# A change to a kernel

A Trainium2 kernel in raw Bass. Each change is traced through the code before it is run; then its result is given, and at the end why.

## The inputs

From the reference program:

~~~python
kernel_name = 'mk_recurrent_d4_jaxref_r8_c0a422'
~~~

The reference program's inputs, by name, type and shape:

~~~text
L0_attn_hidden_states: float32 [2, 1024, 128]
L0_attn_w_q: float32 [32, 128]
L0_attn_w_k: float32 [32, 128]
L0_attn_w_v: float32 [32, 128]
L0_attn_w_o: float32 [128, 32]
L0_attn_gate: float32 [1]
L0_attn_memory: float32 [32, 32]
L0_attn_memory_norm: float32 [32]
L0_ffn_cond: float32 [4, 512, 64]
L0_ffn_mask: float32 [4, 512]
L0_ffn_W_shared: float32 [128, 128]
L0_ffn_W_expert: float32 [128, 128]
L0_ffn_W_gate: float32 [128, 7]
L0_ffn_bias: float32 [128]
L1_attn_W_in: float32 [128, 512]
L1_attn_b_in: float32 [512]
L1_attn_W_xp: float32 [256, 64]
L1_attn_b_xp: float32 [64]
L1_attn_W_dt: float32 [256, 128]
L1_attn_b_dt: float32 [128]
L1_attn_W_out: float32 [256, 128]
L1_attn_b_out: float32 [128]
L1_attn_A_log: float32 [64]
L1_attn_D: float32 [128]
L1_ffn_norm_weight: float32 [128]
L1_ffn_router_w: float32 [8, 128]
L1_ffn_sw1: float32 [128, 512]
L1_ffn_sb1: float32 [512]
L1_ffn_sw2: float32 [512, 128]
L1_ffn_sb2: float32 [128]
L1_ffn_ew1: float32 [8, 128, 512]
L1_ffn_eb1: float32 [8, 512]
L1_ffn_ew2: float32 [8, 512, 128]
L1_ffn_eb2: float32 [8, 128]
L2_attn_w_G: float32 [8, 4, 128]
L2_attn_b_G: float32 [8, 4]
L2_attn_w_K: float32 [8, 64, 128]
L2_attn_w_V: float32 [8, 64, 128]
L2_attn_w_Q: float32 [8, 64, 128]
L2_attn_w_O: float32 [512, 128]
L2_attn_init_K_rec: float32 [4, 32, 64]
L2_attn_init_V_rec: float32 [4, 32, 64]
L2_ffn_W_r: float32 [128, 128]
L2_ffn_W_k: float32 [128, 128]
L2_ffn_W_v: float32 [128, 128]
L2_ffn_mu_r: float32 [128]
L2_ffn_mu_k: float32 [128]
L3_attn_w_qkv: float32 [192, 128]
L3_attn_w_out: float32 [128, 64]
L3_attn_b_out: float32 [128]
L3_ffn_router_w: float32 [16, 128]
L3_ffn_router_bias: float32 [16]
L3_ffn_up_proj: float32 [16, 128, 64]
L3_ffn_gate_proj: float32 [16, 128, 64]
L3_ffn_down_proj: float32 [16, 64, 128]
L3_ffn_sh_gate: float32 [128, 128]
L3_ffn_sh_up: float32 [128, 128]
L3_ffn_sh_down: float32 [128, 128]
~~~

## The kernel

This version passes the check below. Parts that the changes do not touch are left out, as marked.

~~~python
from contextlib import ExitStack
import numpy as np
import concourse.bass as bass
from concourse import mybir
ALU = mybir.AluOpType
ACT = mybir.ActivationFunctionType
AX = mybir.AxisListType
F32 = mybir.dt.float32
BF16 = mybir.dt.bfloat16
U32 = mybir.dt.uint32
B, T, D = 2, 1024, 128
P = 128
GT = 512
G = T // GT
CT = 128
C = GT // CT
# ... lines 17 to 33 left out
NH, NE, L, DK = 8, 4, 32, 64
NB = T // L
GB = GT // L
MB = GB // 2
# ... lines 38 to 88 left out
    at, out = 0, {}
# ... lines 90 to 95 left out
        self.sem, self.batch, self.count, self.reached = sem, batch, 0, reached
    def step(self, *milestone, by=1):
        self.count += by
        if milestone:
            self.reached[(self.batch,) + milestone] = (self.sem.name, self.count)
        return self.sem, by
class Names:
    def __init__(self, table, now):
        self.table, self.now = table, now
# ... lines 105 to 108 left out
def four_layers(nc, known, x_in, cf, cb, p0, s0, p1, b1, s1, eb2, ew1, ew2, p2, bg, p3, wout3, out):
    everything = {}
    with ExitStack() as ctx:
# ... lines 112 to 150 left out
        W2, W3 = packed(w2t, PACK2), packed(w3t, PACK3)
        const = sb("const", [P, columns(CONST)[1]])
        constb = sb("constb", [P, columns(CONSTB)[1]], BF16)
        K, KB = packed(const, CONST), packed(constb, CONSTB)
        ident = K["ident"]
# ... lines 156 to 265 left out
        prob = take([3, 4, L * NE])
        raw = take([3, 4, P])
        pt0 = take([2, 4, P])
        yt = take([4, GT])
        smx = take([4, 12])
# ... lines 271 to 334 left out
        def cs(c):
            return slice(c * CT, (c + 1) * CT)
# ... lines 337 to 346 left out
        with nc.Block() as block:
# ... lines 348 to 420 left out
            def _(pe):
# ... lines 422 to 424 left out
                def at(*m):
                    return at_of(now[1], *m)
                def step(*m):
                    growing.discard((now[1],) + m)
                    return prog["tensor", now[0], now[1]].step(*m)
                def fresh(ring, *job):
                    while True:
                        i = rings[ring][turn[ring] % 4]
                        turn[ring] += 1
                        if owner.get(i) not in growing:
                            break
                    emptied(i)
                    owner[i] = (now[1],) + job
                    if job[0] in ("ff", "s", "o3", "eo") or job[0:2] == ("xc", 1):
                        growing.add(owner[i])
                    reached[job + ("bank",)] = i
                    return bank[i]
# ... lines 442 to 453 left out
                def mm(o, lhsT, rhs, start=True, stop=True):
                    return nc.tensor.matmul(o, lhsT, rhs, start=start, stop=stop, skip_group_check=True)
                def norm(l, g):
                    if l:
                        pe.wait_ge(*at("x", l, g))
                    mm(fresh("slow", "xc", l, g)[:], center[:], xs[:, now[1], gs(g)]).then_inc(*step("xc", l, g))
# ... lines 460 to 464 left out
                def layer0(g):
# ... lines 466 to 519 left out
                    mm(o[:], S0_all["wo"], comb0_all[:, n]).then_inc(*step("s", 0, g))
# ... lines 521 to 546 left out
                def shared(g):
                    for js in ((0, 1), (2, 3)):
                        for j in js:
                            mm(fresh("quick", "h1", g, j)[:], W1["sw1"][:, cs(j)], nm[:, gs(g)]).then_inc(*step("h1", g, j))
# ... lines 551 to 557 left out
                def combined():
                    pe.wait_ge(*at("cmb1"))
                    for g in range(G):
                        o = fresh("quick", "cbt", g)
                        for c in range(C):
                            i = nc.tensor.transpose(o[0:E1, cs(c)], cmb1[:, now[1], g * C + c], ident[:])
                        i.then_inc(*step("cbt", g))
                    yield
                def mamba(g):
                    for js in ((0, 1), (2, 3)):
                        pe.wait_ge(*at("xn", 1, g))
                        for j in js:
                            mm(fresh("quick", "xr", g, j)[:], W1["win"][:, cs(j)], xn[1][:, gs(g)]).then_inc(
# ... lines 571 to 573 left out
                    o = fresh("slow", "dt", g)
                    for j in range(2):
                        i = mm(o[:], W1["wdt"][:, cs(j)], xi[:, j, gs(g)], start=j == 0, stop=j == 1)
# ... lines 577 to 592 left out
                    for j in range(2):
                        i = mm(o[:], W1["wout"][:, cs(j)], xi[:, j, gs(g)], start=j == 0, stop=j == 1)
                    i.then_inc(*step("wo1", g))
                def tail():
                    yield
                    for g in range(G):
                        pe.wait_ge(*at("acc", g))
                        o = fresh("slow", "rt", g)
                        for c in range(C):
                            i = nc.tensor.transpose(o[:, cs(c)], acc[:, g * C + c], ident[:])
# ... lines 603 to 617 left out
                def expert_blocks():
                    def turned(q):
                        o = fresh("slow", "tr1", q)
                        pe.wait_ge(rows_in_sem[q % 2], 16 * (q // 2 + 1))
                        for k in range(len(blocks_of(q))):
                            i = nc.tensor.transpose(o[:, cs(k)], rows_in[:, q % 2, k], ident[:])
                        i.then_inc(*step("tr1", q))
                    def first(k):
# ... lines 626 to 629 left out
                        for half in range(2):
                            o = fresh("quick", "hb", k, half)
                            for j in (2 * half, 2 * half + 1):
                                i = mm(o[:, cs(j % 2)], ring1[:, k % 4, cs(j)], cols_in[:, q % 2, cs(n)])
                            i.then_inc(*step("hb", k, half))
                    def second(k):
                        q, n = group(k), k % NBLK % SB
                        if n == 0:
                            eo[0] = fresh("slow", "eo", q)
# ... lines 639 to 642 left out
                        for half in range(2):
                            pe.wait_ge(*at("hidb", k, half))
                            for j in (2 * half, 2 * half + 1):
                                i = mm(eo[0][:, cs(n)], hidb[:, k % 3, j], w_ew2[:, bass.ds(e + j * P, P)],
# ... lines 647 to 663 left out
                def gates(g):
                    ring = "slow" if g else "quick"
# ... lines 666 to 668 left out
                    for c in range(C):
                        i = mm(o[:, c * 32:(c + 1) * 32], xn[2][:, gs(g)][:, cs(c)], W2["wg"])
                    i.then_inc(*step("gt", g))
                def layer2_rec(g):
                    xg = xn[2][:, gs(g)]
                    def queries(n):
                        o = fresh_pair("q2", g, n)
                        for k in range(2):
                            i = mm(o[k][:], W2["wq"][:, cs(2 * n + k)], xg)
                        i.then_inc(*step("q2", g, n))
                    def sums_turned():
                        o = fresh("slow", "gst", g)
                        pe.wait_ge(*at("sum3", g))
                        nc.tensor.transpose(o[0:3 * C * NE].bitcast(BF16)[:, 0:P], sum3[:].rearrange("p a k -> p (a k)"),
                                            identb[:]).then_inc(*step("gst", g))
                    def decays(c):
                        o = fresh("slow", "ga", g, c)
                        if c == 0:
                            pe.wait_ge(*at("sum_t", g))
                        for e in range(NE):
                            k = c * NE + e
                            i = mm(o[:, cs(e)], sel_p[:, k // 2, k % 2 * H3:k % 2 * H3 + 1].to_broadcast([3 * C * NE, P]),
                                   sum_t[:])
                        i.then_inc(*step("ga", g, c))
                    def spread():
                        o = fresh("slow", "g2", g)
                        growing.add((now[1], "g2", g))
                        pe.wait_ge(*at("gsum", g))
                        for blk in range(4):
                            for j in range(4):
                                i = mm(o[L * j:L * (j + 1), 0:128].rearrange(
                                    "p (a c b e) -> p b c a e", a=2, c=C, b=4)[:, blk], ident[:, L * blk:L * (blk + 1)],
                                       gtm[:, :, j::4])
                        i.then_inc(*prog["tensor", now[0], now[1]].step("g2", g))
                    def products(c):
                        o = fresh_pair("kv2", g, c)
                        for blk in range(4):
                            t = slice((4 * c + blk) * L, (4 * c + blk + 1) * L)
                            cols = slice((blk % 2) * 256, (blk % 2) * 256 + 256)
                            for j in range(4):
                                i = mm(o[blk // 2][L * j:L * (j + 1), cols], xg[:, t],
                                       W2["wkv"].rearrange("p (a j d) -> p j a d", a=2, j=4)[:, j])
                        i.then_inc(*step("kv2", g, c))
                    def states_of(c):
                        o = fresh("slow", "gkv", g, c)
# ... lines 714 to 716 left out
                        for blk in range(4):
                            n = 4 * c + blk
                            for a in range(2):
                                i = mm(o[:, cs(blk)], kvs[:, n % 8, a],
                                       mix[:, c % 2, a, blk].rearrange("p e t -> p (e t)"), start=a == 0, stop=a == 1)
                        i.then_inc(*step("gkv", g, c))
                    def values_of(c):
                        o = fresh("slow", "vt", g, c)
                        pe.wait_ge(*at("rec", g, c))
                        blocks = blocks_in(g, c)
                        for k, blk in enumerate(blocks):
                            src = rec[64:128, blk].rearrange("p e c -> p (e c)")
                            i = nc.tensor.transpose(o[:, k * DK:(k + 1) * DK], src, ident[64:128, 64:128])
# ... lines 730 to 761 left out
                        if g and c == 3:
                            variance(3, 0)
                    queries(1)
                    values_of(C - 2)
                    states_of(C - 1)
                    yield "tail"
                    values_of(C - 1)
                    growing.discard((now[1], "g2", g))
                def layer2_att(g, tail, following):
# ... lines 771 to 777 stand in the diff
                            pe.wait_ge(*at("qf", g, 1))
                        if m % 2 == 0:
                            pe.wait_ge(*at("keys", g, m // 2))
                        for li in range(2):
                            l = 2 * m + li
                            lb = g * GB + l
                            mm(o[0][:, li * 256:li * 256 + 256], qf[0:64, l].rearrange("p j q -> p (j q)"),
                               rec[0:64, lb:lb + 2].rearrange("p b e c -> p b (e c)"))
                            i = mm(o[1][:, li * 256:li * 256 + 256], qf[64:128, l].rearrange("p j q -> p (j q)"),
                                   rec[64:128, lb:lb + 2].rearrange("p b e c -> p b (e c)"))
# ... lines 788 to 823 stand in the diff
                        score(m)
                    for _ in tail:
                        pass
                    pe.wait_ge(*at("xk", g))
                    mm(fresh("slow", "r2", g)[:], W2["wr"], xr[:]).then_inc(*step("r2", g))
                    mm(fresh("slow", "k2", g)[:], W2["wk"], xk[:]).then_inc(*step("k2", g))
                    for m in range(2, MB + 4):
                        if m == 3 and g == 0:
                            gates(1)
                        if m >= 3 and g == 1:
                            next(entry, None)
                        if m < MB:
                            score(m)
                        if m == MB:
                            ahead()
                        if m < MB + 2:
                            turned(m - 2)
                        if m == 2:
                            o = fresh("slow", "v2", g)
                            pe.wait_ge(*at("kr", g))
                            mm(o[:], W2["wv"], kr[:]).then_inc(*step("v2", g))
                        if m >= MB + 2:
# ... lines 846 to 848 left out
                        if m == MB:
                            ahead()
                        if m == MB + 1:
# ... lines 852 to 854 left out
                def entry3(g):
                    xg = xn[3][:, gs(g)]
                    ring = "quick" if g else "slow"
# ... lines 858 to 861 left out
                    for c in range(C):
                        i = mm(o[:, c * E3:(c + 1) * E3], xg[:, cs(c)], W3["rw"])
# ... lines 864 to 868 left out
                    for c in range(C):
                        i = mm(o[:, c * DK:(c + 1) * DK], xg[:, cs(c)], W3["wv"])
                    i.then_inc(*step("v3", g))
                def layer3(g):
                    xg = xn[3][:, gs(g)]
                    def score(c):
# ... lines 875 to 877 left out
                        for k in range(halves):
# ... lines 879 to 881 left out
                            half = slice(k * DK, (k + 1) * DK)
                            i = mm(o[:, 0:keys], q3[half, n * CT:(n + 1) * CT], k3[half, k * GT:k * GT + keys],
# ... lines 884 to 887 left out
                    def turned(c):
                        n = g * C + c
                        for k in range((n + 4) // 4):
                            o = fresh("quick", "pt3", n, k)
                            pe.wait_ge(*at("e3", n, k))
                            for j in range(min(4, n + 1 - 4 * k)):
                                i = nc.tensor.transpose(o[:, cs(j)], p3b[:, n % 2, k * GT + j * CT:
                                                                         k * GT + (j + 1) * CT], ident[:])
                            i.then_inc(*step("pt3", n, k))
                    def values(c):
# ... lines 898 to 907 left out
                    def first(k):
                        wg_, wu_ = ((W3["shg"], W3["shu"]) if k == EP3 else
                                    (W3["gate"][:, cs(k)], W3["up"][:, cs(k)]))
                        mm(fresh("quick", "gate3", g, k)[:], wg_, xg).then_inc(*step("gate3", g, k))
                        mm(fresh("quick", "up3", g, k)[:], wu_, xg).then_inc(*step("up3", g, k))
                    def weights(k):
                        o = fresh("slow", "cb3", g, k)
                        pe.wait_ge(*at("ct3_s", g))
                        mm(o[:], sel_p[:, k], ct3[:, g]).then_inc(*step("cbb3", g, k))
                    def second(k):
                        pe.wait_ge(*at("hh3", g, k))
                        w = W3["shd"] if k == EP3 else W3["down"][:, cs(k)]
# ... lines 920 to 923 left out
                    for i in range(len(units) + 2):
                        if i < len(units):
                            first(units[i])
                        if i == 2:
                            ob = fresh("slow", "o3", g)
                            ff = fresh("slow", "ff", 3, g)
                            o = fresh("slow", "ct3", g)
                            ct_out = o[0:48].bitcast(BF16)
                            pe.wait_ge(*at("cb3", g))
                            for c in range(C):
                                j = nc.tensor.transpose(ct_out[:, cs(c)], cb3[:, g * C + c], identb[:])
# ... lines 935 to 949 left out
                        if i >= 2 and i % 2 == 0 and i // 2 - 1 < C:
                            values(i // 2 - 1)
# ... lines 952 to 955 left out
                        if i == len(units):
                            o = fresh("quick", "ob3", g)
                            pe.wait_ge(*at("ot3", g))
                            for c in range(C):
                                j = nc.tensor.transpose(o[0:DK, cs(c)], ot3[:, g % 2, c], ident[:])
                            j.then_inc(*step("ob3", g))
                            o = fresh("slow", "s", 3, g)
# ... lines 963 to 995 left out
            def _(act):
                now = [0, 0]
                reached = Names(everything, now)
                def at(*m):
                    return at_of(now[1], *m)
                def held(*job):
                    return known.get((now[1],) + job + ("bank",), 0)
                def psum(*job):
                    return bank[held(*job)]
                def step(*m):
                    return prog["scalar", now[0], now[1]].step(*m)
                def after(*needs):
                    s = s_now()
                    if not s.count and now[0]:
                        s = prog["scalar", now[0] - 1, now[1]]
                    if s.count:
                        act.wait_ge(s.sem, s.count)
                    for m in needs:
                        act.wait_ge(*at(*m))
# ... lines 1015 to 1072 left out
                def layer0(g):
# ... lines 1074 to 1083 left out
                    fn(vtok0[:, n, :, 0:DM], kv[:, :, DM:2 * DM], ACT.Copy).then_inc(*step("vtok0", g))
# ... lines 1085 to 1098 left out
                    fn(comb0[:, n], psum("ct0", g)[0:DM], ACT.Copy).then_inc(*step("comb0", g))
                    reached[("ct0", g, "read")] = reached[("comb0", g)]
                def front():
# ... lines 1102 to 1126 left out
                    for g in range(G):
                        act.wait_ge(*at("tok", g))
                        fn(tok[:, g * C:(g + 1) * C], psum("tok", g)[:].rearrange("p (c k) -> p c k", k=P),
                           ACT.Copy).then_inc(*step("tok", g, "read"))
# ... lines 1131 to 1146 left out
                def combined():
                    for g in range(G):
# ... lines 1149 to 1151 left out
                        fn(cbt1[:, gs(g)], psum("cbt", g)[0:E1], ACT.Copy).then_inc(*step("cbt_s", g))
# ... lines 1153 to 1155 left out
                def mamba(g):
# ... lines 1157 to 1190 left out
                    fn(ssum[:, g], psum("ss", g)[:], ACT.Copy, scale=0.5).then_inc(*step("ssum", g))
# ... lines 1192 to 1220 left out
                def expert_blocks():
                    def turned(q):
# ... lines 1223 to 1226 left out
                        fn(cols_in[:, q % 2, 0:n * P], psum("tr1", q)[:, 0:n * P], ACT.Copy).then_inc(*step("cols_in", q))
                        reached[("tr1", q, "read")] = reached[("cols_in", q)]
                    def block(k):
# ... lines 1230 to 1234 left out
                        for j in (2, 3):
                            fn(hidb[:, k % 3, j], psum("hb", k, 1)[:, cs(j - 2)], ACT.Relu,
# ... lines 1237 to 1250 left out
                def layer2_rec(g):
                    def queries(n):
                        after(("q2", g, n), *([("s2", 0, MB - 1)] if g else [("chains",)]))
                        i = held("q2", g, n)
                        fn(qf[:, :, 2 * n:2 * n + 2].rearrange("p l j q -> p j l q"),
                           banks[:, i:i + 2].rearrange("p j (l q) -> p j l q", q=L), ACT.Copy,
                           scale=DK ** -0.5).then_inc(*step("qf", g, n))
                        reached[("q2", g, n, "read")] = reached[("qf", g, n)]
                    def decays(c):
                        needs = [("ga", g, c), ("chains",)]
                        if c >= 2:
                            needs += [("grown", g, c - 2), ("carried", g, c - 2)]
                        elif g:
                            needs += [("grown", 0, c + 2), ("carried", 0, c + 2)]
                        after(*needs)
                        fn(abc[:, c % 2, :, :, 1:L + 1], psum("ga", g, c)[:].rearrange(
                            "p (e b t) -> p e b t", e=NE, b=4), ACT.Relu, scale=-1.0, bias=1.0).then_inc(
                            *step("abc", g, c))
                        reached[("ga", g, c, "read")] = reached[("abc", g, c)]
                    def weights_out():
                        after(("g2", g), *([("mix", 0, C - 1, 1)] if g else [("chains",)]))
                        fn(g2s[:], psum("g2", g)[:, C * 16:2 * C * 16], ACT.Copy).then_inc(*step("g2s", g))
                    def products(c):
                        after(("kv2", g, c), *([("gkv", g, c - 2)] if c >= 2 else [("gkv", 0, c + 2)] if g else []))
                        i = held("kv2", g, c)
                        fn(kvs[:, 4 * (c % 2):4 * (c % 2) + 4], banks[:, i:i + 2].rearrange(
                            "p i (b a d) -> p (i b) a d", b=2, a=2), ACT.Copy).then_inc(*step("kvs", g, c))
                        reached[("kv2", g, c, "read")] = reached[("kvs", g, c)]
                    def values_of(c):
# ... lines 1280 to 1282 left out
                        fn(vt[:, lo:lo + n], psum("vt", g, c)[:, 0:n * DK].rearrange("p (a b) -> p a b", b=DK),
                           ACT.Copy).then_inc(*step("vt_s", g, c))
                        reached[("vt", g, c, "read")] = reached[("vt_s", g, c)]
                        fn(rec[64:128, lo:lo + n], rec[0:64, lo:lo + n], ACT.Copy).then_inc(*step("keys", g, c))
                    def sums_out():
                        after(("gst", g))
                        fn(sum_t[:], psum("gst", g)[0:3 * C * NE].bitcast(BF16)[:, 0:P], ACT.Copy).then_inc(
# ... lines 1290 to 1324 left out
                def layer2_att(g, tail, following):
# ... lines 1326 to 1335 left out
                    def probs(m):
                        needs = [("mx2", g, m)]
                        if m >= 3:
                            needs.append(("pt", g, m - 3))
                        elif g == 1:
                            needs.append(("pt", 0, MB - 1))
                        after(*needs)
                        i = held("s2", g, m)
                        for par in range(2):
                            for li in range(2):
                                k = par * 2 + li
                                fn(prob[:, m % 3, k], bank[i + par][:, li * 256 + P:li * 256 + 2 * P], ACT.Exp,
                                   bias=smx[:, m % 4, k:k + 1],
                                   accum_out=smx[:, m % 4, 4 + k:5 + k]).then_inc(*step("e2", g, m))
                        reached[("s2", g, m, "read")] = reached[("e2", g, m)]
                    def turned(m):
                        needs = [("pt", g, m)]
                        if m >= 3:
                            needs.append(("pv", g, m - 3))
                        elif g == 1:
                            needs.append(("pv", 0, MB - 1))
                        after(*needs)
# ... lines 1358 to 1373 stand in the diff
                            after(("of", g), *([("x", 3, 0)] if g else []))
                            fn(tz[:], of[:], ACT.Tanh, scale=0.25).then_inc(*step("tz", 2, g))
                        if m == 5 and g == 0:
                            gates(1)
                        if m >= 4 and g == 1:
                            next(ahead, None)
                        if 2 <= m < MB + 2:
                            turned(m - 2)
                        if m < MB:
                            probs(m)
                        if m == 0:
                            for _ in tail:
                                pass
# ... lines 1387 to 1394 stand in the diff
                    after(("qk3", g), *([("gkv", 1, C - 1)] if g == 0 else []))
                    for half in range(g + 1):
                        fn(q3[half * DK:(half + 1) * DK, gs(g)], psum("qk3", g)[0:DK], ACT.Copy,
                           scale=DK ** -0.5).then_inc(*step())
                    fn(k3[g * DK:(g + 1) * DK, gs(g)], psum("qk3", g)[DK:P], ACT.Copy).then_inc(*step("k3", g))
                    reached[("qk3", g, "read")] = reached[("k3", g)]
                    yield
                    after(("v3", g))
                    fn(v3[:, g * C:(g + 1) * C], psum("v3", g)[:, 0:C * DK].rearrange(
                        "p (c k) -> p c k", k=DK), ACT.Copy).then_inc(*step("v3_s", g))
# ... lines 1405 to 1408 left out
                def layer3(g):
                    def probs(c):
                        n = g * C + c
                        halves = (n + 4) // 4
                        needs = [("mx3", n)]
                        if n >= 2:
                            needs.append(("pt3", n - 2, (n + 2) // 4 - 1))
                        after(*needs)
# ... lines 1417 to 1422 left out
                    def turned(c):
                        n = g * C + c
                        halves = (n + 4) // 4
                        for k in range(halves):
                            kc = min(4, n + 1 - 4 * k)
                            after(("pt3", n, k), *([("pv3", n - 1, (n + 3) // 4 - 1)] if n else []))
                            fn(pt3[:, k, 0:kc], psum("pt3", n, k)[:, 0:kc * CT].rearrange(
                                "p (a b) -> p a b", b=CT), ACT.Copy).then_inc(*step("pt3_s", n, k))
                            reached[("pt3", n, k, "read")] = reached[("pt3_s", n, k)]
                    units = [EP3] + list(range(EP3))
                    if g == 0:
                        after(("pv", 1, MB - 1))
                    ahead = entry3(1)
                    for i in range(len(units) + 2):
                        if i < len(units):
                            k = units[i]
                            needs = [("gate3", g, k)]
                            if i >= 2:
                                needs.append(("hg3", g, units[i - 2]))
                            elif g:
                                needs.append(("hg3", 0, EP3 - 1))
                            after(*needs)
                            fn(tg3[:, i % 2], psum("gate3", g, k)[:], ACT.Tanh, scale=0.5).then_inc(
                                *step("tg3", g, k))
                        if i == 2:
                            after(("ct3", g))
                            fn(ct3[:, g], psum("ct3", g)[0:48].bitcast(BF16)[:, 0:GT], ACT.Copy).then_inc(
# ... lines 1450 to 1465 left out
                        if i == len(units):
                            after(("ob3", g))
                            fn(o3[:, g], psum("ob3", g)[0:DK], ACT.Copy).then_inc(*step("o3_s", g))
# ... lines 1469 to 1489 left out
            def _(dve):
# ... lines 1491 to 1493 left out
                def at(*m):
                    return at_of(now[1], *m)
                def held(*job):
                    return known.get((now[1],) + job + ("bank",), 0)
                def psum(*job):
                    return bank[held(*job)]
                def step(*m):
                    return prog["vector", now[0], now[1]].step(*m)
                def after(*needs):
                    s = prog["vector", now[0], now[1]]
                    if not s.count and now[0]:
                        s = prog["vector", now[0] - 1, now[1]]
                    if s.count:
                        dve.wait_ge(s.sem, s.count)
                    for m in needs:
                        dve.wait_ge(*at(*m))
# ... lines 1510 to 1531 left out
                def norm0():
# ... lines 1533 to 1547 left out
                    for n in range(B):
                        v.tensor_copy(state[:, n, :, 1], S0["mem"].rearrange("p (a d) -> p a d", a=1).to_broadcast(
# ... lines 1550 to 1583 left out
                def layer0(g):
                    n, j = now[1] * G + g, now[1]
                    cc = slice(n * C, (n + 1) * C)
# ... lines 1587 to 1618 left out
                    v.tensor_tensor(ysc[:, n], psum("y0", g)[:].rearrange("p (c k) -> p c k", k=P),
                                    gw[:, cc, 5:6].to_broadcast([P, C, P]), ALU.mult).then_inc(*step("ysc", g))
# ... lines 1621 to 1633 left out
                    v.tensor_tensor(den[:, n], den[:, n], flag[:, 0:2].rearrange(
                        "p (a k) -> p a k", a=1).to_broadcast([P, C, 2]), ALU.mult).then_inc(*step())
                    after()
                    v.tensor_tensor(parts[:, n], r[:, :, :, 0:DM], den[:, n].rearrange(
                        "p c (k a) -> p c k a", a=1).to_broadcast([P, C, 2, DM]), ALU.mult).then_inc(
# ... lines 1639 to 1674 left out
                def front():
# ... lines 1676 to 1709 left out
                    for k in range(2):
                        v.tensor_tensor(oh1[:, k], io.to_broadcast([P, 2 * C, E1]),
                                        idf1[:, :, k:k + 1].to_broadcast([P, 2 * C, E1]), ALU.is_equal).then_inc(*step())
# ... lines 1713 to 1761 left out
                    v.tensor_tensor(owner_f[:], io.to_broadcast([P, NBLK, E1]), block_f[:].rearrange(
                        "p (k a) -> p k a", a=1).to_broadcast([P, NBLK, E1]), ALU.is_equal).then_inc(*step())
# ... lines 1764 to 1867 left out
                def expert_blocks():
                    def block(k):
# ... lines 1870 to 1874 left out
                        for j in range(2):
                            v.tensor_scalar(hidb[:, k % 3, j], psum("hb", k, 0)[:, cs(j)],
# ... lines 1877 to 1895 left out
                def chains():
# ... lines 1897 to 1902 left out
                    v.tensor_copy(rec[:, 0], W2["init"].rearrange("p (l e) -> p e l", e=NE)).then_inc(*step())
                    v.memset(abc[:, :, :, :, 0:1], 0.0).then_inc(*step("chains"))
                def gates(g):
                    after(("gt", g))
                    v.tensor_tensor(gtm[:].rearrange("p c h e -> p c (h e)"),
                                    psum("gt", g)[:, 0:C * 32].rearrange("p (c k) -> p c k", k=32),
                                    w_bg[:].rearrange("p (a k) -> p a k", a=1).to_broadcast([P, C, 32]),
# ... lines 1910 to 1932 left out
                def shift(g):
# ... lines 1934 to 1938 left out
                    v.scalar_tensor_tensor(xr[:], dx[:], W2["mur"], before, ALU.mult, ALU.add).then_inc(
# ... lines 1940 to 1942 left out
                    v.scalar_tensor_tensor(xk[:], dx[:], W2["muk"], before, ALU.mult, ALU.add).then_inc(
# ... lines 1944 to 1953 left out
                def layer2_rec(g):
# ... lines 1955 to 1963 left out
                    def weigh(c):
                        after(("g2s", g), *([("gkv", g, c - 2)] if c >= 2 else [("gkv", 0, c + 2)] if g else []))
                        gate_ = psum("g2", g)[:, c * 16:(c + 1) * 16].rearrange(
                            "p (b e o) -> p b e o", b=4, o=1).to_broadcast([P, 4, NE, L])
                        v.tensor_tensor(mix[:, c % 2, 0], grown[:, c % 2, :, :, 1:L + 1].rearrange("p e b t -> p b e t"),
# ... lines 1969 to 1976 left out
                    def states_of(c):
                        after(("gkv", g, c))
                        n = g * GB + 4 * c
                        v.tensor_tensor(rec[:, 1 + n:5 + n], psum("gkv", g, c)[:].rearrange(
                            "p (b e t) -> p b e t", b=4, e=NE), carried[:, c % 2, :, :, 1:L + 1].rearrange("p e b t -> p b e t"),
# ... lines 1982 to 2000 left out
                def layer2_att(g, tail, following):
                    def maxima(m):
                        after(("s2", g, m))
                        i = held("s2", g, m)
                        both = banks[:, i:i + 2].rearrange("p a (l b k) -> p (a l) b k", l=2, b=2)
                        v.copy_predicated(both[:, :, 1], older.rearrange("p (a k) -> p a k", a=1).to_broadcast(
                            [P, 4, L * NE]), both[:, :, 0]).then_inc(*step())
                        after()
                        v.tensor_reduce(smx[:, m % 4, 0:4], both[:, :, 1], AX.X, ALU.max, negate=True).then_inc(
                            *step("mx2", g, m))
# ... lines 2011 to 2021 stand in the diff
                    for m in range(MB + 2):
                        if m < MB:
                            maxima(m)
                        if 3 <= m <= 5:
# ... lines 2026 to 2037 stand in the diff
                    after(("rt3", g))
                    v.tensor_tensor(lg3[:, cc], psum("rt3", g)[:, 0:C * E3].rearrange("p (c k) -> p c k", k=E3),
                                    W3["rb"].rearrange("p (a k) -> p a k", a=1).to_broadcast([P, C, E3]),
                                    ALU.add).then_inc(*step("rt3", g, "read"))
                    yield
                    top2(g, lg3, top3, idx3, idf3, E3)
                    v.tensor_tensor(w3s[:, cc, 0], top3[:, cc, 1], top3[:, cc, 0], ALU.subtract).then_inc(
                        *step("gdiff3", g))
                    yield
# ... lines 2047 to 2077 left out
                def layer3(g):
# ... lines 2079 to 2093 left out
                    def scaled():
                        cc = slice(g * C, (g + 1) * C)
# ... lines 2096 to 2101 left out
                        v.tensor_tensor(ot3[:, g % 2], psum("o3", g)[:, 0:C * DK].rearrange(
                            "p (c d) -> p c d", d=DK), sm3[:, cc, 5:6].to_broadcast([P, C, DK]),
                                        ALU.mult).then_inc(*step("ot3", g))
                        reached[("o3", g, "read")] = reached[("ot3", g)]
                    def inner(i, k):
# ... lines 2107 to 2110 left out
                        needs = [("up3", g, k)]
                        if i >= 4:
                            needs.append(("dn3", g, k - 3))
                        elif i == 3:
                            needs.append(("dn3", g, EP3))
                        elif g:
                            needs.append(("ff", 3, 0))
                        after(*needs)
# ... lines 2119 to 2170 left out
            def _(pool):
                now = [1, 0]
                def at(*m):
                    return at_of(now[1], *m)
                def step(*m):
                    return prog["gpsimd", now[0], now[1]].step(*m)
# ... lines 2177 to 2220 left out
                def differences(g, c):
                    lo = g * GB + 4 * c
                    pool.wait_ge(*at("vt_s", g, c))
                    if c == 0 and (g or now[1]):
                        pool.wait_ge(*(at("pv", 0, MB - 1) if g else at_of(0, "pv", 1, MB - 1)))
                    nc.gpsimd.tensor_tensor(vd[:, lo:lo + 4], vt[:, lo:lo + 4], vt[:, lo + 1:lo + 5],
                                            ALU.subtract).then_inc(*step("vd", g, c))
                def sow(g):
                    nc.gpsimd.tensor_copy(seeded[:, :, :, :, 0], W2["init"][:, g * GB * NE:(g + 1) * GB * NE].rearrange(
                        "p (c b e) -> p c e b", b=4, e=NE)).then_inc(*step("seeded", g))
# ... lines 2231 to 2241 left out
                for b in range(B):
                    now[:] = [2, b]
                    for g in range(G):
# ... lines 2245 to 2247 left out
                        for c in range(C):
# ... lines 2249 to 2252 left out
                            nc.gpsimd.tensor_tensor(mix[:, c % 2, 1],
                                                    grown[:, c % 2, :, :, 1:L + 1].rearrange("p e b t -> p b e t"),
                                                    g2s[:, c * 16:(c + 1) * 16].rearrange(
                                                        "p (b e o) -> p b e o", b=4, o=1).to_broadcast([P, 4, NE, L]),
                                                    ALU.mult).then_inc(*step("mix", g, c, 1))
                            if b == 0:
                                advance("G1")
                        if g == 0:
                            pool.wait_ge(*at("carried", 0, C - 1))
                            sow(1)
                        for m in range(MB + 1):
                            if m == 0:
                                for c in range(C - 1):
# ... lines 2266 to 2276 stand in the diff
                                if n >= 2 or g:
                                    pool.wait_ge(*(at("pv", g, n - 2) if n >= 2 else at("pv", 0, MB - 1)))
                                nc.gpsimd.tensor_tensor(pt0[:, n % 2].rearrange("p k (j q) -> p (k j) q", q=L),
                                                        raw[:, n % 3].rearrange("p k (j q) -> p (k j) q", q=L),
                                                        older_t.rearrange("p (a q) -> p a q", a=1).to_broadcast(
                                                            [P, 16, L]), ALU.mult).then_inc(*step("pt0", g, n))
    return everything
def kernel(**inputs):
    import concourse.bacc as bacc
    from concourse.bass_utils import run_bass_kernel_spmd as run
    a = {k: np.asarray(v) for k, v in inputs.items()}
    def rows(w, p=P):
# ... lines 2289 to 2301 left out
    p1 = pack([a["L1_attn_W_in"], rows(a["L1_attn_W_dt"]), rows(a["L1_attn_W_xp"]), rows(a["L1_attn_W_out"]),
               a["L1_ffn_router_w"].T, a["L1_ffn_sw1"], rows(a["L1_ffn_sw2"])], PACK1)
# ... lines 2304 to 2312 left out
    p2 = pack([a["L2_attn_w_G"].reshape(NH * NE, D).T, wkv, a["L2_attn_w_Q"].reshape(NH * DK, D).T,
               rows(a["L2_attn_w_O"]), init, a["L2_ffn_W_r"].T, a["L2_ffn_W_k"].T, a["L2_ffn_W_v"].T,
               col(a["L2_ffn_mu_r"]), col(a["L2_ffn_mu_k"])], PACK2)
    bg = a["L2_attn_b_G"].reshape(NH * NE, 1)
    qkv = a["L3_attn_w_qkv"]
    p3 = pack([qkv[:2 * DK].T, qkv[2 * DK:].T, col(a["L3_attn_b_out"]), a["L3_ffn_router_w"].T,
# ... lines 2319 to 2321 left out
               rows(a["L3_ffn_down_proj"].reshape(E3 * H3, D)),
# ... lines 2323 to 2328 left out
    def build(known):
        nc = bacc.Bacc("TRN2", target_bir_lowering=False, num_devices=1)
        args = [nc.dram_tensor(k, v.shape, mybir.dt.from_np(v.dtype), kind="ExternalInput").ap() for k, v in given.items()]
        args.append(nc.dram_tensor("out_x", (B, P, T), F32, kind="ExternalOutput").ap())
# ... lines 2333 to 2337 left out
~~~

## The check

Each version is built for the chip and then run in the instruction-level simulator with its race detector on. The run must end, and the outputs must be finite and agree with the reference within bounds. A version can fail by a data race, a semaphore race, a deadlock, NaN or inf, wrong values, a read of memory that it has not written, or a refusal by the build. The simulator fills memory that was never written with NaN and refuses most reads of bytes that still belong to an earlier tile.

## Change 1, to the kernel above

~~~diff
--- before.py
+++ after.py
@@ -771,7 +771,7 @@
                     def ahead():
                         for steps in following:
                             next(steps)
-                    pv_bank = {}
+                    s_bank = {}
                     def score(m):
                         o = fresh_pair("s2", g, m)
                         if m == 0:
@@ -788,36 +788,40 @@
                         i.then_inc(*step("s2", g, m))
                     def turned(m):
                         o = fresh("slow", "pt", g, m)
-                        pe.wait_ge(*at("prob", g, m))
+                        pe.wait_ge(*at("e2", g, m))
                         for k in range(4):
                             i = nc.tensor.transpose(o[:, k * P:(k + 1) * P], prob[:, m % 3, k], ident[:])
                         i.then_inc(*step("pt", g, m))
                     def value(m):
-                        if m % 2 == 0:
-                            pv_bank[0] = fresh("slow", "pv", g, m // 2)
-                            if m == 0:
-                                pe.wait_ge(*at("vt_s", g, C - 1))
+                        o = fresh("slow", "pv", g, m)
+                        if m == 0:
+                            pe.wait_ge(*at("vt_s", g, C - 1))
                         pe.wait_ge(*at("raw", g, m))
                         if m % 4 == 0:
                             pe.wait_ge(*at("vd", g, m // 2))
                             pe.wait_ge(*at("vd", g, m // 2 + 1))
+                        pe.wait_ge(*at("rc2", g, m))
+                        for li in range(2):
+                            for par in range(2):
+                                k = 8 + par * 2 + li
+                                mm(o[par * 64:par * 64 + 64, (2 + li) * P:(3 + li) * P],
+                                   smx[:, m % 4, k:k + 1].to_broadcast([P, 64]), ident[:])
                         pe.wait_ge(*at("pt0", g, m))
                         for li in range(2):
                             lb = g * GB + 2 * m + li
-                            cols = slice((m % 2) * 256 + li * P, (m % 2) * 256 + (li + 1) * P)
                             for blk, (values, keys) in enumerate(((vt[:, lb + 1], raw[:, m % 3]),
                                                                   (vd[:, lb], pt0[:, m % 2]))):
                                 for par in range(2):
-                                    i = mm(pv_bank[0][par * 64:par * 64 + 64, cols], values,
+                                    i = mm(o[par * 64:par * 64 + 64, li * P:(li + 1) * P], values,
                                            keys[:, par * 2 + li], start=blk == 0, stop=blk == 1)
                         i.then_inc(*step("pv", g, m))
                     def project(half):
                         if half == 0:
-                            pv_bank[1] = fresh("slow", "s", 2, g)
+                            s_bank[0] = fresh("slow", "s", 2, g)
                         t = slice(half * GT // 2, (half + 1) * GT // 2)
-                        pe.wait_ge(*at("yt", g, 2 * half + 1))
+                        pe.wait_ge(*at("yt", g, half * MB // 2 + MB // 2 - 1))
                         for j in range(4):
-                            i = mm(pv_bank[1][:, t], W2["wo"][:, cs(j)], yt[:, j, t], start=j == 0, stop=j == 3)
+                            i = mm(s_bank[0][:, t], W2["wo"][:, cs(j)], yt[:, j, t], start=j == 0, stop=j == 3)
                         i.then_inc(*(step("s", 2, g) if half else step()))
                     entry = entry3(0)
                     for m in range(2):
@@ -1358,16 +1362,15 @@
                         fn(raw[:, m % 3], psum("pt", g, m)[:].rearrange("p (k q) -> p k q", q=P), ACT.Copy).then_inc(
                             *step("raw", g, m))
                         reached[("pt", g, m, "read")] = reached[("raw", g, m)]
-                    def out_rows(n):
-                        after(("pv", g, 2 * n + 1), *([("s", 2, 0)] if g else []))
-                        if not g and not now[1] and not n:
+                    def out_rows(m):
+                        after(("pv", g, m), *([("s", 2, 0)] if g else []))
+                        if not g and not now[1] and not m:
                             for i in range(2):
                                 act.wait_ge(rows_out_sem[i], 16 * NSB)
-                        t = slice(n * 4 * L, (n + 1) * 4 * L)
+                        t = slice(m * 2 * L, (m + 1) * 2 * L)
                         fn(yt[:, :, t].rearrange("p j (l q) -> p j l q", q=L),
-                           psum("pv", g, n)[:].rearrange("p (l j q) -> p j l q", l=4, j=4), ACT.Copy).then_inc(
-                            *step("yt", g, n))
-                        reached[("pv", g, n, "read")] = reached[("yt", g, n)]
+                           psum("pv", g, m)[:, 0:2 * P].rearrange("p (l j q) -> p j l q", l=2, j=4), ACT.Copy).then_inc(
+                            *step("rows", g, m))
                     ahead = entry3(0)
                     for m in range(MB + 4):
                         if m == 4:
@@ -1387,8 +1390,10 @@
                             gated()
                         if m >= MB + 1:
                             onward()
-                        if m >= 5 and m % 2 == 1:
-                            out_rows((m - 5) // 2)
+                        if m >= 5:
+                            out_rows(m - 5)
+                        if m == MB + 3:
+                            out_rows(MB - 1)
                         if m == MB + 1 or m == MB + 3:
                             onward()
                 def entry3(g):
@@ -2011,11 +2016,18 @@
                     def sums(m):
                         needs = [("e2", g, m)]
                         if m >= 4:
-                            needs.append(("prob", g, m - 4))
+                            needs.append(("pv", g, m - 4))
                         elif g:
-                            needs.append(("prob", 0, MB + m - 4))
+                            needs.append(("pv", 0, MB + m - 4))
                         after(*needs)
                         v.reciprocal(smx[:, m % 4, 8:12], smx[:, m % 4, 4:8]).then_inc(*step("rc2", g, m))
+                    def scaled_rows(m):
+                        after(("rows", g, m))
+                        t = slice(m * 2 * L, (m + 1) * 2 * L)
+                        out_ = yt[:, :, t].rearrange("p j (l q) -> p j l q", q=L)
+                        v.tensor_tensor(out_, out_, psum("pv", g, m)[:, 2 * P:].rearrange("p (l j q) -> p j l q", l=2, j=4),
+                                        ALU.mult).then_inc(*step("yt", g, m))
+                        reached[("pv", g, m, "read")] = reached[("yt", g, m)]
                     side, ahead = mixed(g), route3(0) if g else gates(1)
                     if g:
                         dve.wait_ge(ready["three"], 32)
@@ -2026,12 +2038,16 @@
                             next(side, None)
                         if 1 <= m < MB + 1:
                             sums(m - 1)
+                        if m >= 4:
+                            scaled_rows(m - 4)
                         for _ in range(ATT_SIDE[g].get(m, 0)):
                             next(ahead, None)
                     for _ in ahead:
                         pass
+                    scaled_rows(MB - 2)
                     for steps in following:
                         next(steps)
+                    scaled_rows(MB - 1)
                     finish(2, g, hz[:], 0.25)
                 def route3(g):
                     cc = slice(g * C, (g + 1) * C)
@@ -2266,11 +2282,6 @@
                                     differences(g, c)
                             if m == 1:
                                 differences(g, C - 1)
-                            if m < MB:
-                                pool.wait_ge(*at("rc2", g, m))
-                                nc.gpsimd.tensor_tensor(prob[:, m % 3], prob[:, m % 3],
-                                                        smx[:, m % 4, 8:12].rearrange("p (a b) -> p a b", b=1).to_broadcast(
-                                                            [P, 4, L * NE]), ALU.mult).then_inc(*step("prob", g, m))
                             if m >= 1:
                                 n = m - 1
                                 pool.wait_ge(*at("raw", g, n))
~~~

### Trace

**Step 1. The hunks in order.**
- PE `layer2_att`: `pv_bank` becomes `s_bank`.
- PE `turned`: waits on `e2` (ACT) where it waited on `prob` (Pool).
- PE `value(m)`: one slow bank per m. Four new matmuls broadcast `smx[:, m%4, 8:12]` into columns 256:512; the values go to columns 0:256.
- PE `project(half)`: waits on `yt` 3 or 7.
- ACT `out_rows(m)`: copies 256 columns into `yt` and steps the new name `rows`. It is called for m-5 from m = 5, and for 7 at m = 11.
- DVE `sums`: the slot guard is now `pv`. New `scaled_rows(m)` multiplies `yt` in place by PSUM columns 256:512 and steps `yt`. It is called at m >= 4 and twice after the loop.
- Pool: the `prob` scaling and its `rc2` wait are removed.

Constants: L = 32, GB = 512/32 = 16, MB = 8.

**Step 2. Shapes and values of the broadcast.** `smx[:, m % 4, k:k + 1].to_broadcast([P, 64])` is lhsT [128, 64] and `ident` is the moving operand. The output at (d, q) is the sum over p of smx[p, k] * ident[p, q], which is smx[q, k]. The column k = 8 + par*2 + li matches the prob index par*2 + li that `keys[:, par * 2 + li]` uses. Each normaliser therefore sits at partitions par*64.. and columns (2+li)*128.., exactly 256 columns beyond its value. The scale is per query, and both the `raw` and the `pt0` contributions are linear in it, so moving it behind the sum is algebraically right.

**Step 3. Do the new start flags clear a live partial sum?** The Trainium skill's PSUM page says that `first_mm` clears bits, not data, over the bank for the quadrants written. The four broadcasts finish before the values begin, and their data stays. For li = 0, blk 0: par 0 starts on quadrants 0-1, par 1 on quadrants 2-3. For blk 1 both accumulate with their bits set. li = 1 clears bits only after li = 0 has finished. The sums are sound, and 512 fp32 columns fill exactly one bank.

**Step 4. Operands of `scaled_rows`.** `out_` is [128, 4, 2, 32]. `psum(...)[:, 2 * P:]` as "p (l j q) -> p j l q" with l=2, j=4 is also [128, 4, 2, 32]. One tensor input is in PSUM and the other in SBUF, which VectorE may read. ACT reads the same bank in `out_rows`, but `after(("rows", g, m))` orders the DVE read behind it, so that pair does not collide.

**Step 5. The smx slots.** `sums(4)` overwrites slot 0 columns 8:12, which PE reads in `value(0)`; `needs.append(("pv", g, m - 4))` names pv 0. For g = 1, m = 0 it names pv (0, 4), the last user of slot 0. PE waits `rc2` before reading. Ordered on both sides.

**Step 6. `prob` without Pool.** `probs(m)` steps `e2` four times under one name, and the recorded count is the fourth. PE waits for that count, so all four k slices are complete. The reuse guard `("pt", g, m - 3)` stays on ACT. In the printed code no consumer of `prob` milestones remains. Left-out lines cannot be checked.

**Step 7. `project`.** half 0: 0 + 4 - 1 = 3; half 1: 8//2 + 4 - 1 = 7. Rows 0..3 cover columns 0:256 of `yt`, so the indices fit. The call of `value` stands in left-out lines.

**Step 8. Can the three queues advance together with the new DVE wait on ACT?** Before, DVE in this loop took only `s2` and `e2` for its attention work; now it also waits on `rows`. The printed order, for g = 0, batch 0:

DVE, iteration m: `maxima(m)` if m < 8, then `sums(m - 1)`, then `if m >= 4: scaled_rows(m - 4)`.
- m = 0: maxima(0).
- m = 3: maxima(3), sums(2).
- m = 4: maxima(4) steps `mx2` 4, sums(3), then scaled_rows(0), which waits for `rows` 0.
- m = 5: maxima(5), which steps `mx2` 5.

ACT, iteration m: `turned(m - 2)`, `probs(m)` if m < 8, later `if m >= 5: out_rows(m - 5)`.
- m = 4: turned(2), probs(4), no out_rows.
- m = 5: turned(3), probs(5), then out_rows(0), which steps `rows` 0.

`probs(5)` begins with `needs = [("mx2", g, m)]`, so it waits for `mx2` (0, 5).

**Step 9. Following the cycle.** DVE at m = 4 stands at the `rows` 0 wait. `rows` 0 is incremented only by the `out_rows(0)` activation, which is behind `probs(5)` on ACT. `probs(5)` needs `mx2` (0, 5), incremented by the `tensor_reduce` of `maxima(5)`, which is behind `scaled_rows(0)` on DVE. A wait holds everything later in its engine's instruction stream, so neither queue passes the other.

**Step 10. Is there an escape?** Another increment could satisfy `mx2` 5 only if the vector semaphore reached that count. Counts grow in program order through `self.count += by`, and that count lies beyond the one `scaled_rows(0)` itself adds. The generators do not help: `scaled_rows` is a plain call, not something resumed through `next(side, None)`. The `m < MB` condition holds for 5, so `probs(5)` is emitted. The left-out lines cannot reverse the printed sequence. An off-by-one view: had ACT issued `out_rows(0)` in iteration 4, the wait would clear; the printed condition is `m >= 5`.

**Step 11. The tail, briefly.** The same shape recurs at m = 5 and 6: scaled_rows(1) needs ACT iteration 6, behind probs(6). From m = 7 on, ACT iteration 8 has no `probs`, so only the first three calls close this particular loop. The first already stops everything.

**Step 12. Weighing.** The arithmetic, bank flags, slot guards and operand rules all hold in the printed code. The ordering fault of steps 8 and 9 is independent of timing, since it follows from program order on two in-order queues. No race or bad read was found ahead of it. The forecast is a hang in layer 2 attention, g = 0, batch 0: DVE on `rows` 0 against ACT on `mx2` 5.

Verdict before the run: it deadlocks (chance of passing: 3 in 100).

### Result

The version deadlocked.

~~~text
DeadlockException: Deadlock detected!
simulate(): machine quiescent with 7 timeline(s) still parked — deadlock:
  Core 0: ACT waits for DVE, DVE waits for ACT.
  Core 0: ACT is stuck at I-6761 (Activation, kernel.py:1020): l2_b0_vector (Sem133) is 48 and must be >= 50. DVE I-8817 (TensorTensor, kernel.py:2028) would add 1, but DVE is stuck at it; 108 more instructions would add to it.
  Core 0: DVE is stuck at I-8817 (TensorTensor, kernel.py:2028): l2_b0_scalar (Sem134) is 54 and must be >= 61. ACT I-6761 (Activation, kernel.py:1020) would add 1, but ACT is stuck at it; 104 more instructions would add to it.
  Core 0: PL is stuck at I-10458 (EventSemaphore, just before kernel.py:2290): l2_b0_scalar (Sem134) is 54 and must be >= 56. ACT I-6761 (Activation, kernel.py:1020) would add 1, but ACT is stuck at it; 104 more instructions would add to it.
  Core 0: PE is stuck at I-3757 (EventSemaphore, just before kernel.py:793): l2_b0_vector (Sem133) is 48 and must be >= 50. DVE I-8817 (TensorTensor, kernel.py:2028) would add 1, but DVE is stuck at it; 108 more instructions would add to it.
  Core 0: SP is stuck at I-738 (DMACopy, kernel.py:418): l3_b0_vector (Sem137) is 0 and must be >= 58. DVE I-9116 (TensorScalarPtr, kernel.py:2124) would add 1, but comes 177 instructions after I-8817, where DVE is stuck; 105 more instructions would add to it.
~~~

## Trying a fix

Steps 8 and 9 find this cycle. DVE's 61 is `rows` 0: 55, raw 56, four `e2` to 60, then 61. ACT is thus parked at 55, likely `gates(1)`, ahead of `probs(5)`; its vector 50 follows `scaled_rows(0)`, which makes 49. `out_rows` must precede that work.

~~~diff
--- before.py
+++ after.py
@@ -1391,8 +1391,6 @@
                         if m >= MB + 1:
                             onward()
-                        if m >= 5:
-                            out_rows(m - 5)
-                        if m == MB + 3:
-                            out_rows(MB - 1)
+                        if m >= 4:
+                            out_rows(m - 4)
                         if m == MB + 1 or m == MB + 3:
                             onward()
@@ -2039,10 +2037,11 @@
                         if 1 <= m < MB + 1:
                             sums(m - 1)
-                        if m >= 4:
-                            scaled_rows(m - 4)
                         for _ in range(ATT_SIDE[g].get(m, 0)):
                             next(ahead, None)
+                        if m >= 5:
+                            scaled_rows(m - 5)
                     for _ in ahead:
                         pass
+                    scaled_rows(MB - 3)
                     scaled_rows(MB - 2)
                     for steps in following:
~~~

`rows` k now comes in ACT iteration k + 4, and DVE asks for it at the end of iteration k + 5, after `maxima(k + 5)` and the side work. All eight rows are still copied and scaled once. The risk lies in later waits: a slow bank reused before `yt` frees it, route 3 side work in g = 1, or the left-out `following` steps. These could close another cycle, but the added slack makes a pass more likely than not. Chance of passing: 66 in 100.

The patched version passed the check.

The run confirms that no cycle is left in the simulator; the patched version was not run on a chip. The patch cures the fault and keeps the whole change, but DVE releases the `pv` banks at a later place in its queue than change 1 did. The two moves were not tested apart. "`out_rows` must precede that work" is false: asking later on DVE could also break the printed loop. The forecast's "end of iteration k + 5" holds for k up to 4; rows 5 to 7 follow the loop. "Steps 8 and 9 find this cycle" is not exact: they find the loop through `probs(5)` and `mx2` 5, while the reported one runs through an earlier ACT instruction that waits for vector 50. That this instruction belongs to `gates(1)` is inferred, since its body on ACT is left out.

## Why change 1 failed

A wait holds all later instructions of its queue, so two queues stop for good when each one's missing increment lies behind the other's wait. The rule comes from the code and the message. Before the change, DVE's printed attention work had no wait on `out_rows`, so DVE could run ahead of that copy. A chip would hang too: the Trainium skill's page on debugging hangs lists unsatisfiable semaphore waits as a cause.

The trace in hindsight. The trace's verdict of a deadlock was right. Steps 8 and 9 decided it: `scaled_rows(0)` precedes DVE work that ACT needs before `out_rows(0)`.

Step 8, "m = 5: turned(3), probs(5), then out_rows(0)": the printed `gates(1)` comes first. Step 12, "ACT on `mx2` 5": ACT waits for vector 50, while `mx2` 5 is at least 51, since `scaled_rows(0)` and the `copy_predicated` step come before it. That loop is real but stands behind the reported one.

Step 8, "took only `s2` and `e2`": the old `sums` also waited for `prob`.

The patched version supports the algebra and flags of steps 2 and 3 in the simulator only.

To carry over. When a change makes one in-order queue wait for another, list every instruction that stands ahead of the awaited increment in its queue, side work such as `gates(1)` included, and check that none needs, directly or through a third queue, something issued behind the wait.
